# A change to a kernel

A Trainium2 kernel in Tile. Each change is traced through the code before it is run; then its result is given, and at the end why.

## The inputs

From the reference program:

~~~python
kernel_name = 'mk_conv_preact_d2_conv_nchw256_7c378b'
~~~

The reference program's inputs, by name, type and shape:

~~~text
x: float32 [2, 256, 64, 64]
L0_conv_gamma: float32 [256]
L0_conv_beta: float32 [256]
L0_conv_W_in: float32 [1024, 256]
L0_conv_conv_w: float32 [512, 1, 4]
L0_conv_conv_b: float32 [512]
L0_conv_W_xp: float32 [48, 512]
L0_conv_W_dt: float32 [512, 16]
L0_conv_b_dt: float32 [512]
L0_conv_A_log: float32 [512, 16]
L0_conv_D: float32 [512]
L0_conv_W_out: float32 [256, 512]
L0_conv_W1: float32 [1024, 256]
L0_conv_b1: float32 [1024]
L0_conv_W2: float32 [256, 1024]
L0_conv_b2: float32 [256]
L1_conv_qkv_w: float32 [768, 256]
L1_conv_qkv_b: float32 [768]
~~~

## The kernel

This version passes the check below. Parts that the changes do not touch are left out, as marked.

~~~python
import heapq
import itertools
import math
from contextlib import ExitStack
import concourse.bass as bass
import concourse.tile as tile
from concourse import mybir
from concourse._compat import with_exitstack
from concourse.masks import make_identity
F32 = mybir.dt.float32
F32R = mybir.dt.float32r
AF = mybir.ActivationFunctionType
ALU = mybir.AluOpType
AX = mybir.AxisListType
PSUM = bass.MemoryType.PSUM
DRAM = bass.MemoryType.DRAM
P = 128
T = 512
GROUP = 8
HEADS = 8
D = 32
QUAD = 4
KG = HEADS * D // P
EPS = 1e-5
def group_norm_scales(nc, small, psum_tile, stats, gmat, eps_t, out):
    KC = stats.shape[1]
    mv = [small.tile([P, 2], F32, name=f"gn_mv{k}") for k in range(KC)]
    e = [small.tile([P, 2], F32, name=f"gn_e{k}") for k in range(KC)]
    out += [small.tile([P, 2], F32, name=f"gn_sc{k}") for k in range(KC)]
# ... lines 30 to 32 left out
    ps = psum_tile()
# ... lines 34 to 42 left out
    ps = psum_tile()
    for k in range(KC):
        nc.tensor.matmul(ps[:, k : k + 1], lhsT=gmat, rhs=e[k][:, 1:2], start=True, stop=True)
    yield
    for k in range(KC):
        nc.scalar.activation(e[k][:, 0:1], ps[:, k : k + 1], AF.Ln, bias=eps_t)
        nc.scalar.activation(out[k][:, 1:2], e[k][:, 0:1], AF.Exp, scale=-0.5)
class Slots:
    def __init__(self):
        self.now = 0
        self.waiting = []
    def start(self, slot, gen):
        self.waiting.append([slot, gen])
    def run(self):
        for entry in list(self.waiting):
            if entry[0] <= self.now:
                try:
                    entry[0] = self.now + (next(entry[1]) or 1)
                except StopIteration:
                    self.waiting.remove(entry)
        self.now += 1
class Ring:
    def __init__(self, pool, shape, name, bufs, dtype=F32, free=False):
        self.make = lambda: pool.tile(shape, dtype, name=name, tag=name, bufs=bufs)
        self.bufs, self.free = bufs, free
        self.asked = 0
        self.given = []
class Buf:
    def __init__(self, ring=None, parts=1, tile=None):
        self.ring, self.parts, self.tile = ring, parts, tile
        self.left, self.free, self.given = 0, 0.0, False
    def __getitem__(self, part):
        return (self, part)
class Plan:
    HANDOVER = 0.2
    TABLE = 1.3
    TABLES = {"exp": "natural_log_exp_and_others", "gelu": "gelu_and_others", "silu": "silu_and_others"}
    class Task:
        pass
    def __init__(self, nc):
        self.nc = nc
        self.tasks = []
        self.writer, self.readers = {}, {}
    @staticmethod
    def keys(items):
        for item in items:
            if isinstance(item, Buf):
                for part in range(item.parts):
                    yield item, part
            else:
                yield item
    def add(self, engine, due, cost, emit, reads=(), writes=(), tables=(), lands=0.0):
        if engine == "SP" and due < 32:
            cost = min(cost, 0.8)
        task = Plan.Task()
        task.engine, task.due, task.cost, task.emit = engine, due, cost, emit
        task.tables, task.lands, task.at = tables, lands, len(self.tasks)
        deps = set()
        reads, writes = list(self.keys(reads)), list(self.keys(writes))
        for key in reads:
            deps.add(self.writer.get(key))
        for key in writes:
            deps.add(self.writer.get(key))
            deps.update(self.readers.get(key, ()))
        for key in reads:
            self.readers.setdefault(key, []).append(task)
        for key in writes:
            self.writer[key], self.readers[key] = task, []
        deps -= {None, task}
        task.deps, task.behind = len(deps), []
        task.ready, task.start = 0.0, None
        for dep in deps:
            dep.behind.append(task)
        task.bufs = list({id(b): b for b, _ in reads + writes}.values())
        for buf in task.bufs:
            if buf.ring and not buf.left:
                buf.turn = buf.ring.asked
                buf.ring.asked += 1
            buf.left += 1
        self.tasks.append(task)
    def room(self, task, now):
        for buf in task.bufs:
            ring = buf.ring
            if not ring or buf.given:
                continue
            if not ring.free and len(ring.given) < buf.turn:
                return False
            if len(ring.given) >= ring.bufs:
                old = ring.given[-ring.bufs]
                if old.left or old.free > now:
                    return False
        return True
    def order(self):
        waiting = {}
        for task in self.tasks:
            waiting.setdefault(task.engine, [])
            if not task.deps:
                waiting[task.engine].append(task)
        free = dict.fromkeys(waiting, 0.0)
        times, now = [0.0], 0.0
        table = None
        out = []
        dues = sorted(self.tasks, key=lambda task: task.due)
        oldest = 0
        while len(out) < len(self.tasks):
            now = heapq.heappop(times)
            while times and times[0] <= now:
                heapq.heappop(times)
            for engine, tasks in waiting.items():
                if free[engine] > now:
                    continue
                while dues[oldest].start is not None and oldest + 1 < len(dues):
                    oldest += 1
                best = None
                for task in tasks:
                    if task.ready <= now and task.due <= dues[oldest].due + HORIZON:
                        rank = (task.due + (SWITCH if task.tables and table not in task.tables else 0), task.at)
                        if (best is None or rank < best[0]) and self.room(task, now):
                            best = rank, task
                if best is None:
# ... lines 163 to 167 left out
                end = now + task.cost
                if task.tables and table not in task.tables:
                    table = task.table = task.tables[0]
                    end += self.TABLE
                task.start = now
                free[engine] = end
                done = end + task.lands
                heapq.heappush(times, end)
                heapq.heappush(times, now)
                task.new = [buf for buf in task.bufs if buf.ring and not buf.given]
                for buf in task.new:
                    buf.ring.given.append(buf)
                    buf.given = True
                for buf in task.bufs:
                    buf.left -= 1
                    buf.free = max(buf.free, done + self.HANDOVER)
                    if not buf.left:
                        heapq.heappush(times, buf.free)
                for other in task.behind:
                    other.deps -= 1
                    other.ready = max(other.ready, done + (0 if other.engine == engine else self.HANDOVER))
                    if not other.deps:
                        waiting[other.engine].append(other)
                        heapq.heappush(times, other.ready)
        return out
    def issue(self):
        for task in self.order():
            if task.table:
                self.nc.scalar.preload_act_table_set(self.TABLES[task.table])
            for buf in task.new:
                buf.tile = buf.ring.make()
            task.emit()
SWITCH = 6
HORIZON = 24
QKV = 16
@with_exitstack
def mamba_stage(ctx, tc, xs, stats_out, consts, w, outs, scratch):
    nc = tc.nc
    ident, gmat, lnmat, eps_t = consts
    IMAGES = len(xs)
    C, L = xs[0].shape
    KC = C // P
    NT = L // T
    DI = w["conv_w"].shape[0]
    KD = DI // P
    R = w["W_dtT"].shape[0]
    NP = w["W_xpT"].shape[1]
    N = (NP - R) // 2
    HID = w["W1T"].shape[1]
    KH = HID // P
    TAPS = w["conv_w"].shape[2]
    HALO = TAPS - 1
    NQ = N // QUAD
    PQ = P // QUAD
    LOW = 64
    NS = LOW + NP
    sc = ctx.enter_context(tc.tile_pool(name="l0r", bufs=2))
    wp = ctx.enter_context(tc.tile_pool(name="l0w", bufs=1))
    sb = ctx.enter_context(tc.tile_pool(name="l0s", bufs=2))
    dr = ctx.enter_context(tc.tile_pool(name="l0d", bufs=2, space=DRAM))
    ps = ctx.enter_context(tc.tile_pool(name="l0ps", bufs=2, space=PSUM))
    def ring(name, bufs, n=1, pool=None, rows=P, dtype=F32, free=False):
        return Ring(pool or sb, [rows, T] if n == 1 else [rows, n, T], name, bufs, dtype, free)
    mm = ring("mm", 3, pool=ps, free=True)
    r_yn = ring("yn", 3, KC)
    r_u, r_z = ring("u", KD + 1, pool=sc), ring("z", KD, pool=sc)
    r_xm = Ring(sc, [P, HALO + T], "xm", 3)
    r_tmp = ring("tmp", 3, pool=sc, free=True)
    r_lw, r_dt = ring("lw", 2, pool=sc), ring("dt", 2, pool=sc)
    r_dtr, r_dtur = ring("dt_rep", 4, 2, pool=sc), ring("dtu_rep", 4, 2, pool=sc)
    r_b, r_c = ring("b", NQ, pool=sc), ring("c", NQ, pool=sc)
    r_da0, r_da1 = ring("da0", 3, pool=sc), ring("da1", 2, pool=ps)
    r_bn, r_dbu1 = ring("bn", 2, pool=ps), ring("dbu1", 3, pool=sc)
    r_h, r_y = ring("h", 5, 2, pool=sc), ring("y", 1, pool=ps)
    r_proj, r_bc = ring("proj", 2), ring("bc", 1, rows=NP, pool=sc)
    r_hid, r_xb = ring("hid", 1, KH), ring("x_back", 1, KC)
    r_gn = Ring(sb, [P, 8], "gn", 2)
    plan = Plan(nc)
    add = plan.add
    def image_tile(x, t):
        return x.rearrange("(k p) l -> p k l", p=P)[:, :, bass.ts(t, T)]
    stats_in = [wp.tile([P, KC, NT, nc.vector.BN_STATS_DIM], F32, name=f"stats_in{b}") for b in range(IMAGES)]
    stats_bufs = [Buf(parts=KC * NT, tile=s) for s in stats_in + stats_out]
    def first(b, t, due):
        xt = Buf(r_h)
        load = lambda: nc.sync.dma_start(xt.tile, image_tile(xs[b], t))
        stats = lambda k: nc.vector.bn_stats(stats_in[b][:, k, t, :], xt.tile[:, k, :])
        if b == 0:
            xt.tile = r_h.make()
            load()
            for k in range(KC):
                stats(k)
            return
        add("SP", due, 0.8, load, [], [xt], lands=3.0)
        for k in range(KC):
            add("DVE", due, 0.7, lambda k=k: stats(k), [xt], [stats_bufs[b][k * NT + t]])
    with tc.manual_schedule():
        for t in range(NT):
            first(0, t, 0)
        first_yn = Buf(r_yn, KC)
        first_yn.tile, first_yn.given = r_yn.make(), True
        r_yn.given.append(first_yn)
        nc.sync.dma_start(first_yn.tile, image_tile(xs[0], 0))
    def load_rows(name, src, k):
        t = wp.tile([P, k, src.shape[1]], F32, name=name)
        nc.sync.dma_start(t, src.rearrange("(k p) f -> p k f", p=P))
        return t
    def load_vec(name, src, k):
        t = wp.tile([P, k], F32, name=name)
        nc.sync.dma_start(t, src.rearrange("(k p) -> p k", p=P))
        return t
    gamma = load_vec("gamma", w["gamma"], KC)
    beta = load_vec("beta", w["beta"], KC)
    conv_w = wp.tile([P, KD, TAPS], F32, name="conv_w")
# ... lines 282 to 286 left out
    neg_a = wp.tile([P, KD, QUAD, NQ], F32, name="neg_a")
    nc.sync.dma_start(neg_a, w["A_log"].rearrange("p (k j q) -> p k j q", k=KD, j=QUAD))
    w_dt32 = r_yn.make()[:R, 0, :]
    nc.sync.dma_start(w_dt32, w["W_dtT"])
# ... lines 291 to 295 left out
    sum4 = wp.tile([P, PQ], F32, name="sum4")
# ... lines 297 to 301 left out
    diag_d = wp.tile([P, KD, P], F32, name="diag_d")
    for k in range(KD):
        nc.vector.tensor_scalar_mul(diag_d[:, k, :], perm, d_vec[:, k : k + 1])
    taps = wp.tile([P, KD, TAPS, P], F32, name="taps")
# ... lines 306 to 308 left out
    w_dt = wp.tile([NS, 2, DI], F32R, name="w_dt")
    nc.gpsimd.memset(w_dt.bitcast(F32), 0.0)
    pick = wp.tile([NS, NQ, P], F32R, name="pick")
    for row in (0, LOW):
        rows = slice(row, row + R)
        nc.vector.tensor_copy(w_dt[rows, 0, :], w_dt32)
        nc.vector.tensor_sub(w_dt[rows, 1, :], w_dt32, w_dt[rows, 0, :].bitcast(F32))
    nc.vector.tensor_copy(pick.rearrange("r q p -> r (q p)"), pick32)
    projs = [wp.tile([NS, T], F32R, name=f"proj{i}") for i in range(2)]
    for t in projs:
        nc.gpsimd.memset(t.bitcast(F32), 0.0)
    r_proj.make = itertools.cycle(projs).__next__
    w_out, w_1, w_2 = (
        wp.tile([P, k, C if name != "w_1" else HID], F32, name=name)
# ... lines 323 to 325 left out
    def load_late():
        nc.sync.dma_start(b_qkv, w["qkv_b"].rearrange("(k p) -> p k", p=P))
        for tile_, name in ((w_out, "W_outT"), (w_1, "W1T"), (w_2, "W2T")):
            nc.sync.dma_start(tile_, w[name].rearrange("(k p) f -> p k f", p=P))
    state = wp.tile([P, IMAGES, KD, QUAD, NQ], F32, name="state")
    nc.vector.memset(state, 0.0)
    halo = wp.tile([P, IMAGES, KD, HALO], F32, name="halo")
# ... lines 333 to 335 left out
    scales = wp.tile([P, IMAGES + 1, KC, 2], F32, name="scales")
    scales_buf = Buf(parts=(IMAGES + 1) * KC, tile=scales)
    stored = [Buf() for _ in range(IMAGES * NT)]
    b_qkv = wp.tile([P, 3 * KC], F32, name="b_qkv")
    def matmul(out, pairs):
        for i, (lhsT, rhs) in enumerate(pairs):
            nc.tensor.matmul(out, lhsT=lhsT, rhs=rhs, start=(i == 0), stop=(i == len(pairs) - 1))
    def group_norm(b, k, due):
# ... lines 344 to 346 left out
        def aggregate():
            nc.vector.bn_aggr(s.tile[:, 0:2], (stats_in + stats_out)[b][:, k, :, :].rearrange("p a s -> p (a s)"))
        def spread():
            nc.vector.tensor_copy(s.tile[:, 2:3], p1.tile[:, 0:1])
            nc.vector.tensor_sub(s.tile[:, 3:4], s.tile[:, 0:1], s.tile[:, 2:3])
            nc.vector.scalar_tensor_tensor(
                s.tile[:, 4:5], s.tile[:, 3:4], s.tile[:, 3:4], s.tile[:, 1:2], ALU.mult, ALU.add
            )
        def root():
            nc.scalar.activation(s.tile[:, 5:6], p2.tile[:, 0:1], AF.Ln, bias=eps_t)
            nc.scalar.activation(scales[:, b, k, 1:2], s.tile[:, 5:6], AF.Exp, scale=-0.5)
        def shift():
            nc.vector.scalar_tensor_tensor(
                scales[:, b, k, 0:1], s.tile[:, 2:3], -1.0, scales[:, b, k, 1:2], ALU.mult, ALU.mult
            )
        add("DVE", due, 0.4, aggregate, [stats_bufs[b][k * NT + t] for t in range(NT)], [s])
        add("PE", due, 0.4, lambda: matmul(p1.tile[:, 0:1], [(gmat, s.tile[:, 0:1])]), [s], [p1])
        add("DVE", due, 0.6, spread, [p1], [s])
        add("PE", due, 0.4, lambda: matmul(p2.tile[:, 0:1], [(gmat, s.tile[:, 4:5])]), [s], [p2])
        add("ACT", due, 0.6, root, [p2], [s, out], ("exp",))
        add("DVE", due, 0.2, shift, [s], [out])
    class Tile:
        pass
    tiles = [Tile() for _ in range(IMAGES * NT)]
    STEPS = KD * NQ * 2
    def front(i):
        b, t = divmod(i, NT)
        d = tiles[i]
        due = i * STEPS
        yn = d.yn = Buf(r_yn, KC) if i else first_yn
        def norm(k):
            y = yn.tile[:, k, :]
            nc.scalar.activation(y, y, AF.Identity, bias=scales[:, b, k, 0:1], scale=scales[:, b, k, 1:2])
        if i:
            add("SP", due - 46, 1.7, lambda: nc.sync.dma_start(yn.tile, image_tile(xs[b], t)), [], [yn], lands=3.3)
        for k in range(KC):
            add("ACT", due - 41, 0.75, lambda k=k: norm(k), [yn[k], scales_buf[b * KC + k]], [yn[k]])
        mean = Buf(mm)
        add("PE", due - 40, 1.8, lambda: matmul(mean.tile, [(lnmat, yn.tile[:, k, :]) for k in range(KC)]), [yn], [mean])
        sq = [Buf(r_tmp) for _ in range(KC)]
        var = Buf(mm)
        for k in range(KC):
            def centre(k=k):
                nc.vector.tensor_sub(yn.tile[:, k, :], yn.tile[:, k, :], mean.tile)
            add("DVE", due - 39, 0.7, centre, [mean], [yn[k]])
            square = lambda k=k: nc.scalar.activation(sq[k].tile, yn.tile[:, k, :], AF.Square)
            add("ACT", due - 38, 0.65, square, [yn[k]], [sq[k], var] if k == 0 else [sq[k]])
        def rstd():
            nc.scalar.activation(var.tile, var.tile, AF.Ln, bias=eps_t)
            nc.scalar.activation(var.tile, var.tile, AF.Exp, scale=-0.5)
        add("PE", due - 37, 1.9, lambda: matmul(var.tile, [(lnmat, s.tile) for s in sq]), sq, [var])
        add("ACT", due - 36, 1.25, rstd, [], [var], ("exp",))
        for k in range(KC):
            def scale(k=k):
                y = yn.tile[:, k, :]
                nc.vector.scalar_tensor_tensor(y, y, gamma[:, k : k + 1], var.tile, ALU.mult, ALU.mult)
            def shift(k=k):
                y = yn.tile[:, k, :]
                nc.scalar.activation(y, y, AF.Identity, bias=beta[:, k : k + 1])
            add("DVE", due - 35, 0.75, scale, [var], [yn[k]])
            add("ACT", due - 34, 0.75, shift, [], [yn[k]])
        d.u = [Buf(r_u) for _ in range(KD)]
        for k in range(KD):
            conv(d, b, k, due - 33 + 4 * k)
        pp, bc = Buf(mm), Buf(r_bc)
        proj = d.proj = Buf(r_proj)
        d.bc = Buf(parts=1)
        def project():
            matmul(pp.tile[:NP, :], [(w_xp[:, k, :], d.u[k].tile) for k in range(KD)])
        def halves():
            nc.vector.tensor_sub(proj.tile[LOW:NS, :], pp.tile[:NP, :], proj.tile[:NP, :].bitcast(F32))
        def store_bc():
            d.bc.tile = dr.tile([2 * N, T], F32, name="bc_dram")
            nc.sync.dma_start(d.bc.tile, bc.tile[R:NP, :])
        add("PE", due - 14, 3.6, project, d.u, [pp, proj, bc])
        add("ACT", due - 13, 0.6, lambda: nc.scalar.copy(proj.tile[:NP, :], pp.tile[:NP, :]), [pp], [proj])
        add("ACT", due - 13, 0.6, lambda: nc.scalar.copy(bc.tile, pp.tile[:NP, :]), [pp], [bc])
        add("SP", due - 12, 0.4, store_bc, [bc], [d.bc], lands=1.6)
        add("DVE", due - 12, 0.7, halves, [pp, proj], [proj])
        d.dt, d.dtu = [None] * KD, [None] * KD
        for k in range(KD):
            softplus(d, k, due - 12 + 3 * k + (4 if k else 0))
    def conv(d, b, k, due):
        px, pc, xm = Buf(mm), Buf(mm), Buf(r_xm, 2)
        h = halo_buf[b * KD + k]
        def project():
            matmul(px.tile, [(w_in[:, c, bass.ts(k, P)], d.yn.tile[:, c, :]) for c in range(KC)])
        def convolve():
            matmul(pc.tile, [(taps[:, k, j, :], xm.tile[:, j : j + T]) for j in range(TAPS)])
        def silu():
            nc.scalar.activation(d.u[k].tile, pc.tile, AF.Silu, bias=conv_b[:, k : k + 1])
        add("PE", due, 1.8, project, [d.yn], [px, xm])
        add("POOL", due, 0.2, lambda: nc.gpsimd.tensor_copy(xm.tile[:, 0:HALO], halo[:, b, k, :]), [h], [xm[0]])
        add("ACT", due + 1, 0.6, lambda: nc.scalar.copy(xm.tile[:, HALO:], px.tile), [px], [xm[1]])
        add("POOL", due + 2, 0.2, lambda: nc.gpsimd.tensor_copy(halo[:, b, k, :], xm.tile[:, T:]), [xm], [h])
        add("PE", due + 2, 3.6, convolve, [xm], [pc, d.u[k]])
        add("ACT", due + 4, 0.6, silu, [pc], [d.u[k]], ("silu",))
    def softplus(d, k, due):
        pd, dt, lw, w1 = Buf(mm), Buf(r_dt), Buf(r_lw), Buf(r_tmp)
        bias = b_dt[:, k : k + 1]
        d.dt[k], d.dtu[k] = Buf(), Buf()
        def exps():
            nc.scalar.activation(dt.tile, pd.tile, AF.Relu, bias=bias)
            nc.scalar.activation(pd.tile, pd.tile, AF.Abs, bias=bias)
            nc.scalar.activation(pd.tile, pd.tile, AF.Exp, scale=-1.0)
        def logs():
            nc.scalar.activation(lw.tile, pd.tile, AF.Ln, bias=1.0)
            nc.scalar.activation(w1.tile, pd.tile, AF.Identity, bias=1.0)
        def rest():
            nc.vector.scalar_tensor_tensor(w1.tile, w1.tile, -1.0, pd.tile, ALU.add, ALU.subtract)
        def store(buf, src, name):
            buf.tile = dr.tile([P, T], F32, name=name, bufs=2 * KD)
            nc.sync.dma_start(buf.tile, src.tile)
        add("PE", due, 0.8, lambda: matmul(pd.tile, [(w_dt[:, i, bass.ts(k, P)], d.proj.tile) for i in range(2)]), [d.proj], [pd, dt, lw])
        add("ACT", due + 1, 1.95, exps, [], [pd, dt], ("exp",))
        add("ACT", due + 1, 1.2, logs, [pd], [lw, w1], ("exp",))
        add("DVE", due + 2, 0.7, rest, [pd], [w1])
        add("POOL", due + 3, 1.27, lambda: nc.gpsimd.tensor_sub(lw.tile, lw.tile, w1.tile), [w1], [lw])
        add("POOL", due + 3, 1.27, lambda: nc.gpsimd.tensor_add(dt.tile, dt.tile, lw.tile), [lw], [dt])
        add("SP", due + 3.5, 0.9, lambda: store(d.dt[k], dt, "dt_dram"), [dt], [d.dt[k]], lands=2.0)
        add("POOL", due + 3.5, 1.27, lambda: nc.gpsimd.tensor_mul(lw.tile, dt.tile, d.u[k].tile), [dt, d.u[k]], [lw])
        add("SP", due + 4, 0.9, lambda: store(d.dtu[k], lw, "dtu_dram"), [lw], [d.dtu[k]], lands=2.0)
    def gate(d, k, due):
        pz, z = Buf(mm), Buf(r_z)
        d.z.append(z)
        def project():
            matmul(pz.tile, [(w_in[:, c, bass.ds(DI + k * P, P)], d.yn.tile[:, c, :]) for c in range(KC)])
        add("PE", due, 1.8, project, [d.yn], [pz, z])
        add("ACT", due + 1, 0.6, lambda: nc.scalar.activation(z.tile, pz.tile, AF.Silu), [pz], [z], ("silu",))
    def back(i):
        b, t = divmod(i, NT)
        d = tiles[i]
        due = (i + 1) * STEPS + 3
        yn = d.yn
        for m in range(KC):
            po = Buf(mm)
            def project(k, po=po, m=m):
                nc.tensor.matmul(
                    po.tile, lhsT=w_out[:, k, bass.ts(m, P)], rhs=d.z[k].tile, start=(k == 0), stop=(k == KD - 1)
                )
            for k in range(0, KD, 2):
                reads = d.z if k == 0 else d.z[k : k + 2]
                add("PE", due + 2 * m, 1.9, lambda k=k, project=project: (project(k), project(k + 1)), reads, [po])
            add(
                "DVE",
                due + 2 * m + 1,
                0.7,
# ... lines 494 to 498 left out
        xt = Buf(r_xb, KC)
        add("SP", due + 6, 1.7, lambda: nc.sync.dma_start(xt.tile, image_tile(xs[b], t)), [], [xt], lands=3.3)
        for f in range(KH):
            ph = Buf(mm)
            def up(f=f, ph=ph):
                matmul(ph.tile, [(w_1[:, c, bass.ts(f, P)], yn.tile[:, c, :]) for c in range(KC)])
            def gelu(f=f, ph=ph):
                nc.scalar.activation(hid.tile[:, f, :], ph.tile, AF.Gelu, bias=b_1[:, f : f + 1])
            add("PE", due + 5 + 1.5 * f, 1.9, up, [yn], [ph, hid if f == 0 else hid[f]])
            add("ACT", due + 6 + 1.5 * f, 0.7, gelu, [ph], [hid[f]], ("gelu",))
        for m in range(KC):
            acc = Buf(mm)
            def down(f, acc=acc, m=m):
                if f == 0:
                    nc.tensor.matmul(acc.tile, lhsT=ident, rhs=yn.tile[:, m, :], start=True, stop=False)
                for f in (f, f + 1):
                    nc.tensor.matmul(
                        acc.tile, lhsT=w_2[:, f, bass.ts(m, P)], rhs=hid.tile[:, f, :], start=False, stop=(f == KH - 1)
                    )
            for f in range(0, KH, 2):
                reads = [hid, yn[m]] if f == 0 else [hid[f], hid[f + 1]]
                add("PE", due + 19 + 4 * m + f / 2, 2.7 if f == 0 else 1.8, lambda f=f, down=down: down(f), reads, [acc])
            def end(m=m, acc=acc):
                x = xt.tile[:, m, :]
                nc.vector.scalar_tensor_tensor(x, acc.tile, b_2[:, m : m + 1], x, ALU.add, ALU.add)
                nc.vector.bn_stats(stats_out[b][:, m, t, :], x)
            add("DVE", due + 24 + 4 * m, 1.45, end, [acc], [xt[m], stats_bufs[IMAGES + b][m * NT + t]])
        store = lambda: nc.sync.dma_start(image_tile(outs[b], t), xt.tile)
        add("SP", due + 29, 1.7, store, [xt], [stored[b * NT + t]], lands=3.3)
    def qkv(b, t, due):
        hid = Buf(r_hid, KH)
        halves = [hid[5], hid[6]]
        def flat(a, n):
            return hid.tile[:, a : a + n, :].rearrange("p a t -> p (a t)")
        def weights(c, at, n):
            return flat(0, 3)[:, c * 3 * C + at : c * 3 * C + at + n]
        def load_weights(c):
            nc.sync.dma_start(weights(c, 0, 3 * C), w["qkv_wT"][c * P : (c + 1) * P, :])
        def load():
            nc.sync.dma_start(hid.tile[:, 3:5, :], image_tile(outs[b], t))
        def norm(k):
            x = hid.tile[:, 3 + k, :]
            sc = scales[:, IMAGES + b, k, :]
            nc.scalar.activation(x, x, AF.Identity, bias=sc[:, 0:1], scale=sc[:, 1:2])
        add("SP", due, 1.7, load, [stored[b * NT + t]], [hid], lands=3.3)
        for c in range(KC):
            w_parts = [hid[0]] if c == 0 else [hid[1], hid[2]]
            add("SP", due + 1 + c, 1.3, lambda c=c: load_weights(c), [], w_parts, lands=3.0)
        for k in range(KC):
            add("ACT", due + 2, 0.75, lambda k=k: norm(k), [hid[3 + k], scales_buf[(IMAGES + b) * KC + k]], [hid[3 + k]])
        for n, (i, m) in enumerate(((1, 0), (1, 1), (0, 0), (0, 1))):
            pm = Buf(mm)
            def project(i=i, m=m, pm=pm):
                matmul(pm.tile, [(weights(c, i * C + m * P, P), hid.tile[:, 3 + c, :]) for c in range(KC)])
            def high(i=i, m=m, pm=pm):
                bias = b_qkv[:, i * KC + m : i * KC + m + 1]
                nc.scalar.activation(hid.tile[:, 5, :].bitcast(F32R), pm.tile, AF.Identity, bias=bias)
            def low(i=i, m=m, pm=pm):
                bias = b_qkv[:, i * KC + m : i * KC + m + 1]
                nc.vector.scalar_tensor_tensor(
                    hid.tile[:, 6, :].bitcast(F32R), pm.tile, bias, hid.tile[:, 5, :], ALU.add, ALU.subtract
                )
            def store(i=i, m=m):
                nc.sync.dma_start(
                    scratch.qk[b * KG + m, i, t].rearrange("s c h t -> (c h) s t"), hid.tile[:, 5:7, :]
                )
            at = due + 3 + 2.2 * n
            add("PE", at, 1.8, project, [hid[k] for k in range(5)], [pm, *halves])
            add("ACT", at + 0.5, 0.7, high, [pm], [hid[5]])
            add("DVE", at + 1, 0.7, low, [pm, hid[5]], [hid[6]])
            add("SP", at + 1.5, 1.7, store, halves, [], lands=3.3)
        for j in range(0, T // P, 2):
            pv = Buf(mm)
            def project(j=j, pv=pv):
                for n in range(2):
                    rows = bass.ts(j + n, P)
                    matmul(pv.tile[:, bass.ts(n, C)], [(hid.tile[:, 3 + c, rows], weights(c, 2 * C, C)) for c in range(KC)])
            def store(j=j):
                for g in range(KG):
                    cs = t * (T // P) + j
                    nc.sync.dma_start(
                        scratch.v[b * KG + g, :, cs : cs + 2, :],
                        hid.tile[:, 7, :].rearrange("p (n g c) -> p g n c", n=2, g=KG)[:, g],
                    )
            at = due + 4 + 2.2 * j
            add("PE", at, 1.8, project, [hid[k] for k in range(5)], [pv, hid[7]])
            add("ACT", at + 0.5, 0.7, lambda pv=pv: nc.scalar.copy(hid.tile[:, 7, :], pv.tile), [pv], [hid[7]])
            add("SP", at + 1, 1.0, store, [hid[7]], [], lands=2.5)
    class Step:
        pass
    steps = {}
    def where(g):
        i, r = divmod(g, STEPS)
        k, r = divmod(r, NQ * 2)
        return i, k, r // 2, r % 2 * 2
    def pooled(g):
        return g % 4 != 3
    def load_rep(g, name, src, ring_):
        i, k, _, quarter = where(g)
        rep = Buf(ring_, 2)
        def load():
            rows = src.tile.rearrange("(c j) t -> c (j t)", j=QUAD)[:, quarter * T : (quarter + 2) * T]
            nc.sync.dma_start(rep.tile, rows.unsqueeze(1).to_broadcast([PQ, QUAD, 2 * T]))
        add("SP", g - 7, 1.7, load, [src], [rep], lands=3.3)
        return rep
    def load_row(g, ring_, at):
        i, _, qd, _ = where(g)
        row = Buf(ring_)
        def load():
            src = tiles[i].bc.tile[at + qd * QUAD : at + (qd + 1) * QUAD, :]
            nc.sync.dma_start(row.tile, src.partition_broadcast(PQ))
        add("SP", g - 5, 0.9, load, [tiles[i].bc], [row], lands=3.0)
        return row
    def step(g):
        i, k, qd, quarter = where(g)
        b = i // NT
        d = tiles[i]
        s = steps[g] = Step()
        if qd == 0:
            d.dtu_rep[quarter] = load_rep(g, "dtu_rep", d.dtu[k], r_dtur)
            d.dt_rep[quarter] = load_rep(g, "dt_rep", d.dt[k], r_dtr)
        if k == 0 and quarter == 0:
            d.b.append(load_row(g, r_b, 0))
            d.c.append(load_row(g, r_c, N))
        dt, dtu, rows_b, rows_c = d.dt_rep[quarter], d.dtu_rep[quarter], d.b[qd], d.c[qd]
        states = [((b * KD + k) * QUAD + quarter + j) * NQ + qd for j in range(2)]
        da = [Buf(r_da0), Buf(r_da1)]
        bn, dbu1 = Buf(r_bn), Buf(r_dbu1)
        h = s.h = Buf(r_h, 2)
        def decay(j):
            scale = neg_a[:, k, quarter + j, qd : qd + 1]
            nc.scalar.activation(da[j].tile, dt.tile[:, j, :], AF.Exp, scale=scale)
        def broadcast_b():
            matmul(bn.tile, [(pick[:, qd, :], d.proj.tile)])
        def times_b(engine, out, j, rows):
            engine.tensor_mul(out.tile, dtu.tile[:, j, :], rows.tile)
        def scan(j):
            dbu = dbu1 if j else bn
            initial = state[:, b, k, quarter + j, qd : qd + 1]
            nc.vector.tensor_tensor_scan(h.tile[:, j, :], da[j].tile, dbu.tile, initial, ALU.mult, ALU.add)
        def keep():
            nc.scalar.copy(state[:, b, k, quarter : quarter + 2, qd : qd + 1], h.tile[:, :, T - 1 : T])
        def times_c():
            nc.gpsimd.tensor_tensor(h.tile, h.tile, rows_c.tile.unsqueeze(1).to_broadcast([P, 2, T]), ALU.mult)
        for j in range(2):
            add("ACT", g - 6 + j, 0.71, lambda j=j: decay(j), [dt[j]], [da[j]], ("exp",))
        add("PE", g - 6, 0.4, broadcast_b, [d.proj], [bn])
        if pooled(g):
            add("POOL", g - 6, 1.27, lambda: times_b(nc.gpsimd, dbu1, 1, rows_b), [dtu[1], rows_b], [dbu1])
        else:
            add("DVE", g, 0.7, lambda: times_b(nc.vector, dbu1, 1, bn), [dtu[1], bn], [dbu1])
        add("DVE", g, 0.7, lambda: times_b(nc.vector, bn, 0, bn), [dtu[0]], [bn])
        for j, dbu in ((1, dbu1), (0, bn)):
            add("DVE", g, 1.27, lambda j=j: scan(j), [da[j], dbu, state_buf[states[j]]], [h[j]])
        add("ACT", g - 6, 0.25, keep, [h], [state_buf[at] for at in states])
        add("POOL", g - 4, 2.36, times_c, [rows_c], [h])
        if quarter == 0:
            return
        if qd == 0:
            d.y = Buf(r_y)
        y = d.y
        pair = [steps.pop(g - 1), steps.pop(g)]
        def add_up():
            if qd == 0:
                nc.tensor.matmul(y.tile, lhsT=diag_d[:, k, :], rhs=d.u[k].tile, start=True, stop=False)
            for j in range(QUAD):
                nc.tensor.matmul(
                    y.tile[j * PQ : (j + 1) * PQ, :],
                    lhsT=sum4,
                    rhs=pair[j // 2].h.tile[:, j % 2, :],
                    start=False,
                    stop=(qd == NQ - 1),
                )
        add("PE", g - 3, 1.9 if qd == 0 else 1.1, add_up, [s.h for s in pair] + ([d.u[k]] if qd == 0 else []), [y])
        if qd == NQ - 1:
            add("DVE", g + 2.5, 0.7, lambda: nc.vector.tensor_mul(d.z[k].tile, y.tile, d.z[k].tile), [y], [d.z[k]])
    for b in range(IMAGES):
        for t in range(NT if b else 0):
            first(b, t, -24)
    for b in range(IMAGES):
        for k in range(KC):
            group_norm(b, k, -12 if b else -48)
    add("SP", -20, 2.4, load_late, [], [late_buf], lands=12.0)
    front(0)
    for i, d in enumerate(tiles):
        d.z, d.b, d.c, d.dt_rep, d.dtu_rep = [], [], [], {}, {}
        if i + 1 < len(tiles):
            front(i + 1)
        for k in range(KD):
            gate(d, k, i * STEPS + 8 * k - 1)
            for g in range(NQ * 2):
                step(i * STEPS + k * NQ * 2 + g)
        back(i)
        t = i + 1 - NT
        if 0 <= t < NT:
            if t == 0:
                for k in range(KC):
                    group_norm(IMAGES, k, (i + 1) * STEPS + QKV - 1)
# ... lines 697 to 699 left out
class Scratch:
    def __init__(self, pool, groups, L):
        self.qk = pool.tile([groups, 2, L // T, 2, D, 4, T], F32, name="qk_dram")
        self.v = pool.tile([groups, P, L // P, P], F32, name="v_dram")
        self.x = pool.tile([groups, P, L], F32, name="x_dram")
    def image(self, b):
        return self.x[b * KG : (b + 1) * KG].rearrange("g c t -> (g c) t")
def load_stack(queue, dst, src, which):
    src = src.rearrange("s c h t -> s c (h t)")
    dst = dst.rearrange("p h t -> p (h t)").bitcast(F32)
    for i in range(2):
        if which:
            queue.dma_start(dst[2 * i * D : 2 * (i + 1) * D, :], src.rearrange("s c x -> (s c) x"))
        else:
            for j in range(2):
                queue.dma_start(dst[(2 * i + j) * D : (2 * i + j + 1) * D, :], src[i])
@with_exitstack
def attention(ctx, tc, stats, consts, w, outs, scratch, range_t):
    nc = tc.nc
    ident, gmat, _, eps_t = consts
    C, L = outs[0].shape
    KC = C // P
    NT = L // T
    NC = L // P
    SCALE = 1.0 / math.sqrt(D)
    p2 = ctx.enter_context(tc.tile_pool(name="l1p2", bufs=2))
    wp = ctx.enter_context(tc.tile_pool(name="l1w", bufs=1))
    ps_s = ctx.enter_context(tc.tile_pool(name="l1pss", bufs=3, space=PSUM))
    ps_2 = ctx.enter_context(tc.tile_pool(name="l1ps2", bufs=1, space=PSUM))
    ps_o = ctx.enter_context(tc.tile_pool(name="l1pso", bufs=1, space=PSUM))
    b_qkv = wp.tile([P, 3 * KC], F32, name="b_qkv")
    nc.sync.dma_start(b_qkv, w["qkv_b"].rearrange("(k p) -> p k", p=P))
    ones = wp.tile([P, D], F32, name="ones")
    nc.gpsimd.memset(ones, 1.0)
    v = wp.tile([P, NC, C], F32, name="v")
    kp = ctx.enter_context(tc.tile_pool(name="l1k", bufs=NT))
    ep = ctx.enter_context(tc.tile_pool(name="l1e", bufs=5))
    ec = ctx.enter_context(tc.tile_pool(name="l1c", bufs=2))
    p1 = ctx.enter_context(tc.tile_pool(name="l1p1", bufs=1))
    p3 = ctx.enter_context(tc.tile_pool(name="l1p3", bufs=2))
    kq = ctx.enter_context(tc.tile_pool(name="l1kq", bufs=1))
    w_qkv = wp.tile([P, KC, 3 * C], F32, name="w_qkv")
    gn = []
    side = Slots()
    def s_tile():
        return ps_s.tile([P, 2, T], F32, name="s", tag="s")
    def chunk():
        return ec.tile([P, 2, 2, T, 2], F32, name="chunk")
    FIRST = 3
    xn = {}
    def load_x(t):
        if t >= NT:
            return
        if t < 2:
            if t == 0:
                xn["q"] = p2.tile([P, 4, T], F32R, name="q").bitcast(F32)
            xn[t] = xn["q"][:, KC * t : KC * t + KC, :]
        else:
            xn[t] = ep.tile([P, KC, T], F32, name="e")
        nc.sync.dma_start(xn[t], scratch.image(1).rearrange("(k p) l -> p k l", p=P)[:, :, bass.ts(t, T)])
    def normalise(t):
        for c in range(KC):
            nc.vector.tensor_scalar(
                xn[t][:, c, :], xn[t][:, c, :], gn[c][:, 0:1], gn[c][:, 1:2], ALU.subtract, ALU.mult
            )
    def project(t, i):
# ... lines 766 to 818 left out
    def image(b):
        x, out = scratch.image(b), outs[b]
        keys, queries = {}, {}
        def load_keys(g, t, queue=nc.sync):
            k = keys[g, t] = (kq if g and t == 0 else kp).tile([P, 4, T], F32R, name="k")
            load_stack(queue, k, scratch.qk[b * KG + g, 1, t], 1)
        def load_queries(i, queue=nc.sync):
            if i < KG * NT:
                g, t = divmod(i, NT)
                q = queries[i] = p2.tile([P, 4, T], F32R, name="q")
                load_stack(queue, q, scratch.qk[b * KG + g, 0, t], 0)
        def load_prepared():
            def load_values(g, t, queue=nc.sync):
                cs = bass.ts(t, T // P)
                queue.dma_start(v[:, cs, g * P : (g + 1) * P], scratch.v[b * KG + g, :, cs, :])
# ... lines 834 to 844 left out
        S = KG * NT * NC
        SHARED = [c for c in range(8, NC) if c % 8 in (0, 2, 4, 5, 6)]
# ... lines 847 to 863 left out
        def exponentials(s, half):
            if half == 0 and s % NC < NC - 1:
                k = place(s % NC)
                first = s % NC == 0 or k == 1 and s % NC > 1
                todo[s].chunk = (todo.pop("chunk", None) or chunk()) if first else todo[s - 1].chunk
                e = todo[s].chunk[:, k // 2, :, :, k % 2]
            else:
                e = ep.tile([P, 2, T], F32, name="e")
            nc.scalar.activation(e, todo[s].s[half], AF.Exp, scale=SCALE)
            todo[s].e.append(e)
        def place(c):
            return c if c < 4 else 1 + (c - 4) % 3
        def sum_chunk(s, out):
            terms = todo[s].chunk.rearrange("p q h t k -> p (h t) q k")
            nc.vector.tensor_reduce(out, terms, AX.XY, ALU.add)
        def values(s):
            i, c = divmod(s, NC)
            g = i // NT
            if c == 0:
                tiles[i].po = ps_o.tile([P, T], F32, name="po")
# ... lines 884 to 891 left out
        def add_up(s):
# ... lines 893 to 895 left out
            if c == NC - 2:
                tile_.acc = p1.tile([P, 3, T], F32, name="acc_sb")
# ... lines 898 to 901 left out
            if c == 0:
                tile_.acc_p = p3.tile([P, 2, T], F32, name="acc_p")
# ... lines 904 to 908 left out
            elif c in SHARED:
                if c == SHARED[0]:
                    tile_.acc_2 = ps_2.tile([P, T], F32, name="acc_2", tag="a2")
# ... lines 912 to 917 left out
        def finish(i):
# ... lines 919 to 921 left out
            po = p1.tile([P, T], F32, name="po_sb")
# ... lines 923 to 926 left out
            res = p3.tile([P, T], F32, name="res")
            nc.sync.dma_start(res, x[g * P : (g + 1) * P, cols])
            yield 3
            ps = ps_2.tile([P, T], F32, name="sums_ps", tag="a2")
# ... lines 931 to 934 left out
            sums = p1.tile([P, T], F32, name="sums")
            nc.vector.tensor_copy(sums, ps)
            yield
            r = p1.tile([P, T], F32, name="r")
# ... lines 939 to 949 left out
        def run():
            s = 0
            while s <= S or b == 1 and side.waiting:
                i, c = divmod(s, NC)
                if s < S:
# ... lines 955 to 987 left out
    with tc.manual_schedule():
# ... lines 989 to 992 left out
        side.start(1, group_norm_scales(nc, wp, lambda: ps_2.tile([P, T], F32, name="gn_ps", tag="a2"), stats[1], gmat, eps_t, gn))
# ... lines 994 to 999 left out
def out_of_range(ctx, tc, range_t):
    nc = tc.nc
    pool = ctx.enter_context(tc.tile_pool(name="range", bufs=1))
    ps = ctx.enter_context(tc.tile_pool(name="range_ps", bufs=1, space=PSUM))
    all_rows = pool.tile([P, 1], F32, name="all_rows")
    nc.vector.memset(all_rows, 1.0)
    top = pool.tile([P, 2], F32, name="range_top")
    nc.vector.tensor_reduce(top, range_t, AX.X, ALU.max)
    bad = pool.tile([P, 2], F32, name="range_bad")
    nc.vector.tensor_scalar(bad, top, 1e25, None, ALU.is_gt)
    count = ps.tile([1, 2], F32, name="range_count")
    nc.tensor.matmul(count, lhsT=all_rows, rhs=bad, start=True, stop=True)
    flag = pool.tile([1, 1], F32, name="range_flag")
    nc.vector.tensor_reduce(flag, count, AX.X, ALU.max)
    nc.vector.tensor_scalar_min(flag, flag, 1.0)
    flag_i = pool.tile([1, 1], mybir.dt.int32, name="range_flag_i")
# ... lines 1016 to 1018 left out
def attention_any_range(ctx, tc, consts, w, out, scratch):
    nc = tc.nc
    ident = consts[0]
    groups, _, L = scratch.x.shape
    B, C, _ = out.shape
    NT = L // T
    NC = L // P
    SCALE = 1.0 / math.sqrt(D)
    out = out.rearrange("b (g c) t -> (b g) c t", c=P)
    p1 = ctx.enter_context(tc.tile_pool(name="g1", bufs=1))
    p2 = ctx.enter_context(tc.tile_pool(name="g2", bufs=2))
    ps = ctx.enter_context(tc.tile_pool(name="gps", bufs=2, space=PSUM))
    bv = p1.tile([P, B, KG], F32, name="g_bv")
    for b in range(B):
        nc.sync.dma_start(bv[:, b, :], w["qkv_b"][2 * C : 3 * C].rearrange("(g c) -> c g", c=P))
    ones = p1.tile([P, D], F32, name="g_ones")
    nc.vector.memset(ones, 1.0)
    with tc.For_i(0, groups, 1) as g:
        k = p1.tile([P, NT, 4, T], F32R, name="g_k")
        for t in range(NT):
            load_stack(nc.sync, k[:, t], scratch.qk[bass.ds(g, 1), 1, t].rearrange("o s c h t -> (o s) c h t"), 1)
        v = p1.tile([P, NC, P], F32, name="g_v")
        nc.sync.dma_start(v, scratch.v[bass.ds(g, 1)].rearrange("o p s c -> (o p) s c"))
        bias = p1.tile([P, 1], F32, name="g_bias")
        nc.vector.tensor_copy(bias, bv.rearrange("p b g -> p (b g)")[:, bass.ds(g, 1)])
        with tc.For_i(0, NT, 1) as t:
            q = p1.tile([P, 4, T], F32R, name="g_q")
            load_stack(nc.sync, q, scratch.qk[bass.ds(g, 1), 0, bass.ds(t, 1)].rearrange("o n s c h t -> (o n s) c h t"), 0)
            o = p1.tile([P, T], F32, name="g_o")
            x = p1.tile([P, T], F32, name="g_x")
            nc.sync.dma_start(x, scratch.x[bass.ds(g, 1), :, bass.ds(t * T, T)].rearrange("o c t -> (o c) t"))
            for h in range(4):
                def logits(c):
                    s = ps.tile([P, T], F32, name="g_s")
                    nc.tensor.matmul(s, lhsT=k[:, c * P // T, h, c * P % T : c * P % T + P], rhs=q[:, h, :], start=True, stop=True)
                    return s
                top = p1.tile([P, T], F32, name="g_top")
# ... lines 1056 to 1058 left out
                high = ps.tile([P, T], F32, name="g_high")
                for i in range(T // P):
                    tr = ps.tile([P, P], F32, name="g_tr")
                    nc.tensor.transpose(tr, top[:, bass.ts(i, P)], ident)
                    col = p2.tile([P, 1], F32, name="g_col")
                    nc.vector.tensor_reduce(col, tr, AX.X, ALU.max)
                    wide = p2.tile([P, P], F32, name="g_wide")
# ... lines 1066 to 1068 left out
                po = ps.tile([2 * D, T], F32, name="g_po", bufs=1)
                for c in range(NC):
                    e = p2.tile([P, T], F32, name="g_e")
# ... lines 1072 to 1077 left out
                r = p2.tile([D, T], F32, name="g_r")
# ... lines 1079 to 1083 left out
def conv_preact_kernel(ctx: ExitStack, tc: tile.TileContext, x: bass.AP, w: dict, out: bass.AP):
    nc = tc.nc
    B, C, L = x.shape
    KC = C // P
    NT = L // T
    const = ctx.enter_context(tc.tile_pool(name="const", bufs=1))
    ident = const.tile([P, P], F32, name="ident")
    make_identity(nc, ident)
    gmat = const.tile([P, P], F32, name="gmat")
    nc.sync.dma_start(gmat, w["group_mean"])
    lnmat = const.tile([P, P], F32, name="lnmat")
    nc.vector.memset(lnmat, 1.0 / C)
    eps_t = const.tile([P, 1], F32, name="eps_t")
    nc.vector.memset(eps_t, EPS)
    consts = (ident, gmat, lnmat, eps_t)
    scratch = Scratch(ctx.enter_context(tc.tile_pool(name="scratch", bufs=1, space=DRAM)), B * KG, L)
    range_t = const.tile([P, 2, B * KG * NT], F32, name="range_t")
    stats1 = [const.tile([P, KC, NT, nc.vector.BN_STATS_DIM], F32, name=f"stats1{b}") for b in range(B)]
# ... lines 1102 to 1106 left out
def kernel(**inputs):
# ... lines 1108 to 1110 left out
    given = {n: np.asarray(a) for n, a in inputs.items()}
    B, C, H, W = given["x"].shape
# ... lines 1113 to 1139 left out
    aps = {
        n: nc.dram_tensor(f"in_{n}", a.shape, mybir.dt.from_np(a.dtype), kind="ExternalInput").ap()
        for n, a in arrays.items()
    }
    out = nc.dram_tensor("out", (B, C, H * W), F32, kind="ExternalOutput").ap()
# ... lines 1145 to 1149 left out
~~~

## The check

Each version is built for the chip and then run in the instruction-level simulator with its race detector on. The run must end, and the outputs must be finite and agree with the reference within bounds. A version can fail by a data race, a semaphore race, a deadlock, NaN or inf, wrong values, a read of memory that it has not written, or a refusal by the build. The simulator fills memory that was never written with NaN and refuses most reads of bytes that still belong to an earlier tile. Tile gives a tile its slot at its first write; tiles of one tag take their slots in the order in which the code first writes them, while other ready work may be reordered; a deadlock over slots is found when the kernel is built.

## Change 1, to the kernel above

~~~diff
--- before.py
+++ after.py
@@ -121,14 +121,16 @@
             buf.left += 1
         self.tasks.append(task)
     def room(self, task, now):
+        taken = {}
         for buf in task.bufs:
             ring = buf.ring
             if not ring or buf.given:
                 continue
-            if not ring.free and len(ring.given) < buf.turn:
+            n = taken[ring] = taken.get(ring, -1) + 1
+            if not ring.free and len(ring.given) + n < buf.turn:
                 return False
-            if len(ring.given) >= ring.bufs:
-                old = ring.given[-ring.bufs]
+            if len(ring.given) + n >= ring.bufs:
+                old = ring.given[n - ring.bufs]
                 if old.left or old.free > now:
                     return False
         return True
@@ -234,10 +236,10 @@
     r_xm = Ring(sc, [P, HALO + T], "xm", 3)
     r_tmp = ring("tmp", 3, pool=sc, free=True)
     r_lw, r_dt = ring("lw", 2, pool=sc), ring("dt", 2, pool=sc)
-    r_dtr, r_dtur = ring("dt_rep", 4, 2, pool=sc), ring("dtu_rep", 4, 2, pool=sc)
+    r_dtr, r_dtur = ring("dt_rep", 4, 2, pool=sc), ring("dtu_rep", 2, QUAD, pool=sc)
     r_b, r_c = ring("b", NQ, pool=sc), ring("c", NQ, pool=sc)
     r_da0, r_da1 = ring("da0", 3, pool=sc), ring("da1", 2, pool=ps)
-    r_bn, r_dbu1 = ring("bn", 2, pool=ps), ring("dbu1", 3, pool=sc)
+    r_bn, r_dbu1 = ring("bn", 2, pool=ps), ring("dbu1", 2, 2, pool=sc)
     r_h, r_y = ring("h", 5, 2, pool=sc), ring("y", 1, pool=ps)
     r_proj, r_bc = ring("proj", 2), ring("bc", 1, rows=NP, pool=sc)
     r_hid, r_xb = ring("hid", 1, KH), ring("x_back", 1, KC)
@@ -436,9 +438,9 @@
         def silu():
             nc.scalar.activation(d.u[k].tile, pc.tile, AF.Silu, bias=conv_b[:, k : k + 1])
         add("PE", due, 1.8, project, [d.yn], [px, xm])
-        add("POOL", due, 0.2, lambda: nc.gpsimd.tensor_copy(xm.tile[:, 0:HALO], halo[:, b, k, :]), [h], [xm[0]])
+        add("ACT", due, 0.25, lambda: nc.scalar.copy(xm.tile[:, 0:HALO], halo[:, b, k, :]), [h], [xm[0]])
         add("ACT", due + 1, 0.6, lambda: nc.scalar.copy(xm.tile[:, HALO:], px.tile), [px], [xm[1]])
-        add("POOL", due + 2, 0.2, lambda: nc.gpsimd.tensor_copy(halo[:, b, k, :], xm.tile[:, T:]), [xm], [h])
+        add("ACT", due + 2, 0.25, lambda: nc.scalar.copy(halo[:, b, k, :], xm.tile[:, T:]), [xm], [h])
         add("PE", due + 2, 3.6, convolve, [xm], [pc, d.u[k]])
         add("ACT", due + 4, 0.6, silu, [pc], [d.u[k]], ("silu",))
     def softplus(d, k, due):
@@ -591,16 +593,13 @@
         i, r = divmod(g, STEPS)
         k, r = divmod(r, NQ * 2)
         return i, k, r // 2, r % 2 * 2
-    def pooled(g):
-        return g % 4 != 3
-    def load_rep(g, name, src, ring_):
-        i, k, _, quarter = where(g)
-        rep = Buf(ring_, 2)
+    def pooled(pair):
+        return pair * 11 % 16 < 11
+    def load_rep(g, src, rep, at, quarter):
         def load():
             rows = src.tile.rearrange("(c j) t -> c (j t)", j=QUAD)[:, quarter * T : (quarter + 2) * T]
-            nc.sync.dma_start(rep.tile, rows.unsqueeze(1).to_broadcast([PQ, QUAD, 2 * T]))
-        add("SP", g - 7, 1.7, load, [src], [rep], lands=3.3)
-        return rep
+            nc.sync.dma_start(rep.tile[:, at : at + 2, :], rows.unsqueeze(1).to_broadcast([PQ, QUAD, 2 * T]))
+        add("SP", g - 7, 1.7, load, [src], [rep[at], rep[at + 1]], lands=3.3)
     def load_row(g, ring_, at):
         i, _, qd, _ = where(g)
         row = Buf(ring_)
@@ -615,27 +614,39 @@
         d = tiles[i]
         s = steps[g] = Step()
         if qd == 0:
-            d.dtu_rep[quarter] = load_rep(g, "dtu_rep", d.dtu[k], r_dtur)
-            d.dt_rep[quarter] = load_rep(g, "dt_rep", d.dt[k], r_dtr)
+            if quarter == 0:
+                d.dtu_rep = Buf(r_dtur, QUAD)
+                load_rep(g, d.dtu[k], d.dtu_rep, 0, 0)
+            d.dt_rep[quarter] = Buf(r_dtr, 2)
+            load_rep(g, d.dt[k], d.dt_rep[quarter], 0, quarter)
+            if quarter == 0:
+                load_rep(g, d.dtu[k], d.dtu_rep, 2, 2)
         if k == 0 and quarter == 0:
             d.b.append(load_row(g, r_b, 0))
             d.c.append(load_row(g, r_c, N))
-        dt, dtu, rows_b, rows_c = d.dt_rep[quarter], d.dtu_rep[quarter], d.b[qd], d.c[qd]
+        dt, dtu, rows_b, rows_c = d.dt_rep[quarter], d.dtu_rep, d.b[qd], d.c[qd]
         states = [((b * KD + k) * QUAD + quarter + j) * NQ + qd for j in range(2)]
         da = [Buf(r_da0), Buf(r_da1)]
-        bn, dbu1 = Buf(r_bn), Buf(r_dbu1)
+        bn = Buf(r_bn)
+        if quarter == 0:
+            d.dbu1 = Buf(r_dbu1, 2)
+        dbu1 = d.dbu1
         h = s.h = Buf(r_h, 2)
         def decay(j):
             scale = neg_a[:, k, quarter + j, qd : qd + 1]
             nc.scalar.activation(da[j].tile, dt.tile[:, j, :], AF.Exp, scale=scale)
         def broadcast_b():
             matmul(bn.tile, [(pick[:, qd, :], d.proj.tile)])
-        def times_b(engine, out, j, rows):
-            engine.tensor_mul(out.tile, dtu.tile[:, j, :], rows.tile)
+        def times_b(j):
+            out = dbu1.tile[:, quarter // 2, :] if j else bn.tile
+            nc.vector.tensor_mul(out, dtu.tile[:, quarter + j, :], bn.tile)
+        def both_times_b():
+            odd = dtu.tile.rearrange("p (q j) t -> p j q t", j=2)[:, 1]
+            nc.gpsimd.tensor_tensor(dbu1.tile, odd, rows_b.tile.unsqueeze(1).to_broadcast([P, 2, T]), ALU.mult)
         def scan(j):
-            dbu = dbu1 if j else bn
+            dbu = dbu1.tile[:, quarter // 2, :] if j else bn.tile
             initial = state[:, b, k, quarter + j, qd : qd + 1]
-            nc.vector.tensor_tensor_scan(h.tile[:, j, :], da[j].tile, dbu.tile, initial, ALU.mult, ALU.add)
+            nc.vector.tensor_tensor_scan(h.tile[:, j, :], da[j].tile, dbu, initial, ALU.mult, ALU.add)
         def keep():
             nc.scalar.copy(state[:, b, k, quarter : quarter + 2, qd : qd + 1], h.tile[:, :, T - 1 : T])
         def times_c():
@@ -643,12 +654,12 @@
         for j in range(2):
             add("ACT", g - 6 + j, 0.71, lambda j=j: decay(j), [dt[j]], [da[j]], ("exp",))
         add("PE", g - 6, 0.4, broadcast_b, [d.proj], [bn])
-        if pooled(g):
-            add("POOL", g - 6, 1.27, lambda: times_b(nc.gpsimd, dbu1, 1, rows_b), [dtu[1], rows_b], [dbu1])
-        else:
-            add("DVE", g, 0.7, lambda: times_b(nc.vector, dbu1, 1, bn), [dtu[1], bn], [dbu1])
-        add("DVE", g, 0.7, lambda: times_b(nc.vector, bn, 0, bn), [dtu[0]], [bn])
-        for j, dbu in ((1, dbu1), (0, bn)):
+        if not pooled(g // 2):
+            add("DVE", g, 0.7, lambda: times_b(1), [dtu[quarter + 1], bn], [dbu1[quarter // 2]])
+        elif quarter == 0:
+            add("POOL", g - 6, 2.36, both_times_b, [dtu[1], dtu[3], rows_b], [dbu1])
+        add("DVE", g, 0.7, lambda: times_b(0), [dtu[quarter]], [bn])
+        for j, dbu in ((1, dbu1[quarter // 2]), (0, bn)):
             add("DVE", g, 1.27, lambda j=j: scan(j), [da[j], dbu, state_buf[states[j]]], [h[j]])
         add("ACT", g - 6, 0.25, keep, [h], [state_buf[at] for at in states])
         add("POOL", g - 4, 2.36, times_c, [rows_c], [h])
@@ -681,7 +692,7 @@
     add("SP", -20, 2.4, load_late, [], [late_buf], lands=12.0)
     front(0)
     for i, d in enumerate(tiles):
-        d.z, d.b, d.c, d.dt_rep, d.dtu_rep = [], [], [], {}, {}
+        d.z, d.b, d.c, d.dt_rep = [], [], [], {}
         if i + 1 < len(tiles):
             front(i + 1)
         for k in range(KD):
~~~

### Trace

1. Hunks in order.
 - `room`: a per-ring counter `taken` shifts the turn test and the index of the old buffer.
 - Rings: `dtu_rep` goes from 4 × `[P, 2, T]` to 2 × `[P, 4, T]`; `dbu1` goes from 3 × `[P, T]` to 2 × `[P, 2, T]`, both in SBUF pool `sc`.
 - `conv`: both halo copies move from POOL to ACT.
 - `pooled` now takes a pair number; `load_rep` fills a slice `at : at + 2` of a tile given to it.
 - `step`: one `dtu_rep` per k, one `dbu1` per pair, `both_times_b` on POOL, new part keys.
 - The reset of `d.dtu_rep` goes away.

2. `room`. For a task with one new buffer of a ring, `taken.get(ring, -1) + 1` is 0, and both tests are the old ones. For a second one n is 1: with `len(given)` = 1 and `bufs` = 2, the test 2 >= 2 holds and `given[-1]` is item 0, the holder of the slot wanted. `Ring` defines no equality, so it hashes by identity. `task.new` appends in the order of `task.bufs`, which is also the order that assigned `turn`. This closes.

3. Constants. `pair * 11 % 16` fits 16 pairs per tile, and `gate(d, k, i * STEPS + 8 * k - 1)` gives `NQ * 2` = 8, so NQ = 4, KD = 4, STEPS = 32. `QUAD` = 4 gives N = 16. The cost 3.6 of `convolve` equals that of the four-matmul `project`, so TAPS = 4 and HALO = 3. KC = 2 from C = 256, DI = 512. `hid[7]` and `flat(0, 3)` give KH = 8, HID = 1024. IMAGES = 2.

4. Indices of the products. In `both_times_b`, `"p (q j) t -> p j q t"` with j = 2 and `[:, 1]` selects parts 1 and 3 of `dtu`. `times_b(1)` reads `quarter + 1`, which is 1 or 3, and writes `dbu1[quarter // 2]`, 0 or 1. `scan(1)` reads the same half. For g = 0 (pair 0, product 0, pooled) POOL writes both halves. Pair 1 gives 11, not pooled, so DVE writes half 0 at g = 2 and half 1 at g = 3. Pair 15 gives 165 % 16 = 5, pooled. Even g always has quarter 0, so `d.dbu1` exists before the odd step. Each closure captures the local `dbu1` and `dtu`. Every half is written before its scan.

5. Does the unpooled product read `bn` after the in-place product? `times_b(1)` is added first, reads `bn`, and `times_b(0)` writes `bn`, so the plan orders them and DVE holds both. The GpSimd operands are all SBUF (`dbu1`, `dtu`, `rows_b`); the DVE products take one PSUM input, `bn`. Legal.

6. `load_rep`. The destination slice `rep.tile[:, at : at + 2, :]` has 1024 adjacent elements per partition, and the source supplies 32 × 4 × 1024. The slice stays within its row and partitions remain dim 0. The two loads name parts 0, 1 and 2, 3; `both_times_b` names `dtu[1]` and `dtu[3]`, so it waits for both.

7. Can two `dtu_rep` slots lock? A new one is asked per k. The load for k + 1 needs the one for k - 1 to have `left` = 0, whose last users are DVE products near the end of its eight steps. Those do not depend on the k + 1 load. For `dbu1`, pair p + 2 needs the scans of pair p, which wait on neither later pair. An unpooled pair taken at g merely delays the POOL product of the next pair. No cycle found.

8. Halo copies on ACT. `xm` is created by the PE task; the ACT copy of columns 0:3 and the copy of `HALO:` write it, and `convolve` reads both parts. `halo[:, b, k, :]` is keyed by `h` in both directions. Could the first writes of `xm` invert between k and k + 1? The halo copy of k is ready earlier and has the lower `due`, so it is picked first. The removed POOL waits are replaced by Tile's own tracking.

9. Space. `dtu_rep` stays at 16384 bytes. `dbu1` goes from 6144 to 8192, plus 2048. Is there room? `kp` with `bufs=NT` and the sizes in `attention` suit NT = 8, taken here by inference. Pool `sc` after the change: u 10240, z 8192, xm 3 × 2080 = 6240, tmp 6144, lw 4096, dt 4096, dt_rep 16384, dtu_rep 16384, b 8192, c 8192, da0 6144, dbu1 8192, h 20480, bc 2048. Sum 125024.

10. Pool `sb`: yn 12288, hid 16384, x_back 4096, gn 64; sum 32832 (`r_proj.make` is replaced, so proj is not in it). Pool `wp`, printed: stats_in 1536, gamma, beta and conv_w 128, neg_a 256, sum4 128, diag_d 2048, taps 8192, w_dt 4096, pick 2048, projs 4096, w_out 4096, w_1 8192, w_2 8192, state 512, halo 96, scales 64, b_qkv 32; sum 43712. Names used but created in left-out lines: `w_in` as `[P, 2, 1024]` 8192, `w_xp` 768, five small vectors 160; sum 9120. Pool `const`: three matrices 1536, eps_t 32, range_t 256, stats1 1536; sum 3360.

11. Total: 125024 + 32832 + 43712 + 9120 + 3360 = 214048. The Trainium skill's SBUF page gives 224 KiB per partition, about 208 KiB after the DMA-descriptor scratch, which is 212992. Before the change the sum is 212000, which fits by 992; after it the sum is over by 1056. As a cross-check, the attention stage sums to about 210560, so both stages of the passing version sit just under the same limit. `perm`, if it has its own tile, would add 512 more.

12. What could overturn this: NT = 4 would take about 1664 bytes off, and `kernel` is left out in part, so a smaller descriptor scratch cannot be excluded. All these pools are entered on the context of `mamba_stage`, so they are live together.

13. Weighing. Values, order and slots of the new products close on the part keys and on `room`. The 2048-byte growth of `dbu1` is the only place that does not close: by the sum it passes the limit before anything runs. The likely outcome is a refusal by the build for lack of space, with a pass remaining possible if the limit or an inferred size differs.

Verdict before the run: the build refuses it (chance of passing: 42 in 100).

### Result

The version passed the check.

## Why change 1 passed

A near version read memory that it had not written, or went out of bounds:

~~~text
RuntimeError: Attempt to read data for sbuf tensor dtu_rep_472 (id: 97) accessed memory that's partially uninitialized
~~~

From that version to this one:

~~~diff
--- before.py
+++ after.py
@@ -596,6 +596,5 @@
     def pooled(pair):
         return pair * 11 % 16 < 11
-    def load_rep(g, src, rep, at):
-        quarter = where(g)[3]
+    def load_rep(g, src, rep, at, quarter):
         def load():
             rows = src.tile.rearrange("(c j) t -> c (j t)", j=QUAD)[:, quarter * T : (quarter + 2) * T]
@@ -618,7 +617,9 @@
             if quarter == 0:
                 d.dtu_rep = Buf(r_dtur, QUAD)
-            load_rep(g, d.dtu[k], d.dtu_rep, quarter)
+                load_rep(g, d.dtu[k], d.dtu_rep, 0, 0)
             d.dt_rep[quarter] = Buf(r_dtr, 2)
-            load_rep(g, d.dt[k], d.dt_rep[quarter], 0)
+            load_rep(g, d.dt[k], d.dt_rep[quarter], 0, quarter)
+            if quarter == 0:
+                load_rep(g, d.dtu[k], d.dtu_rep, 2, 2)
         if k == 0 and quarter == 0:
             d.b.append(load_row(g, r_b, 0))
~~~

The weakest place is the read of parts 1 and 3 by `both_times_b`, which is added only when `quarter == 0`. The rule comes from the code: `add` takes a read's dependency from `self.writer.get(key)`, so only a writer added earlier counts. A writer added later sees the read in `self.readers` and waits behind it.

In the near version each step with `qd == 0` called `load_rep(g, d.dtu[k], d.dtu_rep, quarter)`. Parts 2 and 3 were therefore loaded by a task added in the quarter 2 step, after `both_times_b`. The key `dtu[3]` had no writer then; the product was issued before the load that fills it, and that load was ordered after the read. The message, `dtu_rep_472` "partially uninitialized", fits a tile with parts 0 and 1 filled and part 3 not. It does not name the reader, but in the printed code this POOL product is the only one that reads a part of `dtu` before the load of that part is added.

Here `load_rep(g, d.dtu[k], d.dtu_rep, 2, 2)` stands under `if quarter == 0:` in the `qd == 0` block, before the product is added. `quarter` is an argument now, because `where(g)[3]` would give 0 for this load and fetch the wrong columns. In the kernel before the change no product read across quarters: each read one part of its own quarter's tile, whose load was added first. The pass says nothing about a chip.

The trace in hindsight. Steps 9 to 11 went wrong: "after it the sum is over by 1056". The addition is right (214048 against 212992), but some of the inputs were guessed. NT = 8 was "by inference", and `stats_in` at 1536 implies a `BN_STATS_DIM` of 12, which is not printed. The Trainium skill gives 208 KiB only as approximate. Step 12 itself noted that NT = 4 takes about 1664 off, which gives 212384 and fits. A statistics width of 6 at NT = 8 would take 1536 off and fit too. Which input was wrong is not shown. Step 12 also says that all these pools are entered on the context of `mamba_stage`; the pool `const` is entered in `conv_preact_kernel`, though it is live at the same time. A margin of 1056 bytes on such inputs supported no refusal, and step 11's figure of about 210560 for attention had no sum behind it.

Step 6 reached the right place but closed it too early: "names `dtu[1]` and `dtu[3]`, so it waits for both". Naming a part gives no wait unless its writer was added before. `deps.add(self.writer.get(key))` and the position of the `2, 2` load before `both_times_b` would have closed it.

To carry over. When one product is widened to read parts that several loads fill, check that every such load is added to the plan before the product, since this `add` links a read only to writers already recorded.
